# A change to a kernel

A Trainium2 kernel in raw Bass. Each change is traced through the code before it is run; then its result is given, and at the end why.

## The inputs

The reference program's inputs, by name, type and shape:

~~~text
x: float32 [256, 512]
src: int32 [8192]
dst: int32 [8192]
L0_gnn_W: float32 [512, 512]
L0_gnn_b: float32 [512]
L0_gnn_diffusion_weights: float32 [4]
L0_mix_w_qkv: float32 [1536, 512]
L0_mix_w_out: float32 [512, 512]
L0_mix_gamma: float32 [512]
L0_ffn_w_gating: float32 [512, 16]
L0_ffn_w1: float32 [16, 512, 64]
L0_ffn_w2: float32 [16, 64, 512]
L1_gnn_W1: float32 [512, 512]
L1_gnn_a_src1: float32 [8, 64]
L1_gnn_a_dst1: float32 [8, 64]
L1_gnn_b1: float32 [512]
L1_gnn_g1: float32 [512]
L1_gnn_beta1: float32 [512]
L1_gnn_W2: float32 [512, 512]
L1_gnn_a_src2: float32 [1, 512]
L1_gnn_a_dst2: float32 [1, 512]
L1_gnn_b2: float32 [512]
L1_gnn_g2: float32 [512]
L1_gnn_beta2: float32 [512]
L1_mix_W_qkv: float32 [512, 1536]
L1_mix_W_out: float32 [512, 512]
L1_mix_b_out: float32 [512]
L1_ffn_Wr: float32 [512, 8]
L1_ffn_br: float32 [8]
L1_ffn_W1: float32 [8, 512, 64]
L1_ffn_b1: float32 [8, 64]
L1_ffn_W2: float32 [8, 64, 512]
L1_ffn_b2: float32 [8, 512]
~~~

## The kernel

This version passes the check below. Parts that the changes do not touch are left out, as marked.

~~~python
import concourse.bass as bass
from concourse import mybir
from contextlib import ExitStack
def gps_two_layers(nc, A, out):
    f32, bf16, f32r = mybir.dt.float32, mybir.dt.bfloat16, mybir.dt.float32r
    i32, u32 = mybir.dt.int32, mybir.dt.uint32
    ALU, ACT, AX = mybir.AluOpType, mybir.ActivationFunctionType, mybir.AxisListType
    P = 128
    N, D = A["x"].shape
    T = N // P
    C = D // P
    EDGES = A["src"].shape[0]
    ET = EDGES // P
    H, HD = 8, 64
    STEPS = A["diffusion"].shape[0] - 1
    EXPERTS = (16, 8)
    FF = 64
    CAP0 = max(min(N, int(N * 2 * 2.0 / EXPERTS[0])), 4)
    CAP1 = max(1, -int(-1.25 * N * 2 // EXPERTS[1]))
    EPS, GATE_EPS = 1e-5, 1e-9
    SLOPE = 0.2
    BIG = 3.0e38
    FAR = 1.0e30
    FIELD_BITS = 12
    FIELD = float(1 << FIELD_BITS)
    ctx = ExitStack()
    with ctx:
        def sb(name, shape, dt=f32):
            return ctx.enter_context(nc.sbuf_tensor(name, shape, dt))
        def sem(name):
            return ctx.enter_context(nc.semaphore(name))
        UNIT, RAWS = 2 * D, 18
        raw = sb("raw", [P, RAWS, UNIT])
        ORDER = ["k0", "q0", "v0", "gnn0", "out0", "w1t", "w2t", "up0", "down0",
# ... lines 35 to 41 left out
        U = len(units)
        class Weight:
            def __init__(self, name):
                self.first, self.width = unit_of[name], A[name].shape[2]
                self.units = A[name].shape[1] * self.width // UNIT
            def unit(self, c):
                return self.first + c * self.width // UNIT
            def at(self, c, c0=0, c1=None):
                o = c * self.width + c0
                n = (self.width if c1 is None else c1) - c0
                return raw[:, (self.first + o // UNIT) % RAWS, o % UNIT:o % UNIT + n]
        ring = sb("ring", [P, 4 * 1024])
        RING = 20
# ... lines 55 to 58 left out
        w_router = sb("w_router", [P, C, EXPERTS[1]])
        row_names = ["b_gnn0", "gamma0", "b1", "g1", "beta1", "b2", "g2", "beta2", "b_out1"]
        rows = sb("rows", [P, len(row_names), D])
        row = {n: rows[:, i, :] for i, n in enumerate(row_names)}
        diffusion = sb("diffusion", [P, STEPS + 1])
        b_router = sb("b_router", [P, EXPERTS[1]])
# ... lines 65 to 71 left out
        before = sb("before", [P, P])
# ... lines 73 to 80 left out
        radix = sb("radix", [P, ET])
        xa = sb("xa", [P, T, D])
        xb = sb("xb", [P, T, D])
        xn = sb("xn", [P, T, D])
        xT = sb("xT", [P, C, N])
        q = sb("q", [P, T, D])
        v = sb("v", [P, T, D])
        ek = sb("ek", [P, T, D])
        ekT = sb("ekT", [P, C, N])
        qT = ekT
        yT = sb("yT", [P, C, N])
        ctxbd = sb("ctxbd", [P, C, P])
        hr = sb("hr", [P, T, D])
        sums_i = hr[:, 0, :].bitcast(i32).rearrange("p (g n) -> p g n", g=2)
        sums = hr[:, 1, :].rearrange("p (g n) -> p g n", g=2)
        steps = sb("steps", [P, N + 1])
        both_hi = sb("both_hi", [P, 2, T * D], f32r)
        both_lo = sb("both_lo", [P, 2, T * D], f32r)
        cur_hi = both_hi[:, :, :].rearrange("p i (t n) -> p i t n", t=T)
        cur_lo = both_lo[:, :, :].rearrange("p i (t n) -> p i t n", t=T)
        diffused = sb("diffused", [P, T, D])
        b_down1 = diffused[0:EXPERTS[1], 0, :]
        mixed = v
        count = sb("count", [P, T, N])
        countT = sb("countT", [P, T, N])
        linked = sb("linked", [P, T, N], f32r)
        far = sb("far", [P, T, N])
        iota_i = far[:, 0, :].bitcast(i32)
        edges_i = far[:, 1, 0:2 * ET].bitcast(i32).rearrange("p (a j) -> p a j", a=2)
        hx = sb("hx", [P, T, H, HD + 1])
        h2 = ek
        g_a = hr
        g_b = diffused
        x1g = xn
        A2 = 2 * H + 2
        wa = sb("wa", [P, C, A2])
        al = sb("al", [P, T, 2 * H])
        rows_hi = sb("rows_hi", [EXPERTS[0], 2, N], f32r)
        rows_lo = sb("rows_lo", [EXPERTS[0], 2, N], f32r)
        alT_hi, alT_lo = rows_hi[:, 1, :], rows_lo[:, 1, :]
        mT_hi, mT_lo = rows_hi[:, 0, :], rows_lo[:, 0, :]
        gateT_hi, gateT_lo = rows_hi[:, 1, :], rows_lo[:, 1, :]
        mx = sb("mx", [P, T, H])
        less = sb("less", [P, T, 2 * H])
        mz = less[:, :, 0:H]
        junk = [g[:, :, :].rearrange("p t (a n) -> p (t a) n", a=2) for g in (g_a, g_b)]
        attblk = sb("attblk", [P, C, 2 * H])
        stats = sb("stats", [P, T, 6])
        mv = sb("mv", [P, T, 2])
        veps = sb("veps", [P, T])
        rstd = sb("rstd", [P, T])
        kmax = sb("kmax", [P, C])
        ksum = sb("ksum", [P, C])
        kinv = sb("kinv", [P, C])
        qmax = sb("qmax", [P, T, H])
# ... lines 136 to 152 left out
        bank = [ctx.enter_context(nc.psum_tensor(f"bank{i}", [P, 512], f32)) for i in range(8)]
# ... lines 154 to 158 left out
        xT_full, xT_ready = sem("xT_full"), [sem("xT_ready0"), sem("xT_ready1")]
        k_full, kmax_ready, ekT_ready, ek_full, ek_ready = (sem(n) for n in
            ["k_full", "kmax_ready", "ekT_ready", "ek_full", "ek_ready"])
        q_full, q_shifted, q_exp, q_ready, qT_full, qT_ready = (sem(n) for n in
            ["q_full", "q_shifted", "q_exp", "q_ready", "qT_full", "qT_ready"])
        v_full, v_ready, ctx_full, ctx_ready = (sem(n) for n in
            ["v_full", "v_ready", "ctx_full", "ctx_ready"])
        yT_full, yT_ready, o_full, mix_ready = (sem(n) for n in
            ["yT_full", "yT_ready", "o_full", "mix_ready"])
# ... lines 168 to 189 left out
        dve_step, pool_step = sem("dve_step"), sem("pool_step")
# ... lines 191 to 196 left out
        def arrived(u):
            return raw_in[u % RAWS], 16 * (u // RAWS + 1)
        block = ctx.enter_context(nc.Block())
        def half(b, i, n=N):
            return bank[b][:, i * n:(i + 1) * n]
        @block.sync
        def _(sp):
            for t in range(T):
                sp.dma_start(xa[:, t, :], A["x"][t * P:(t + 1) * P, :]).then_inc(x_in[t], 16)
            def load(u0, u1):
                for u in range(u0, u1):
                    if u >= RAWS:
                        sp.wait_ge(*last_read[units[u - RAWS][0]])
                    sp.dma_start(raw[:, u % RAWS, :], units[u][1]).then_inc(raw_in[u % RAWS], 16)
# ... lines 211 to 214 left out
            for n in row_names:
                sp.dma_start(row[n], A[n].partition_broadcast(P)).then_inc(small_in, 16)
            sp.dma_start(b_router[:, :], A["b_router"].partition_broadcast(P)).then_inc(small_in, 16)
            sp.dma_start(b_up1[:, :], A["b_up1"]).then_inc(small_in, 16)
# ... lines 219 to 225 left out
            for t in range(T):
                sp.wait_ge(out_ready, t + 1)
                sp.dma_start(out[t * P:(t + 1) * P, :], xa[:, t, :]).then_inc(stored, 16)
            sp.wait_ge(stored, 16 * T)
        SMALLS = 16 * (2 + len(row_names) + 7)
        @block.gpsimd
        def _(pool):
            n = [0]
            def then(ins):
                n[0] += 1
                ins.then_inc(pool_step, 1)
                pool.wait_ge(pool_step, n[0])
            def fill(dst, base, pattern, cm):
                then(nc.gpsimd.affine_select(out=dst, in_=dst.bitcast(f32), compare_op=ALU.not_equal, fill=1.0,
                                             base=base, pattern=pattern, channel_multiplier=cm))
# ... lines 241 to 243 left out
            fill(ident[:, :], 0, [[-1, P]], 1)
            nc.gpsimd.memset(ctxbd[:, :, :], 0.0).then_inc(consts, 1)
            def roots(i):
                for t in range(T):
                    pool.wait_ge(var_ready, T * i + t + 1)
                    nc.gpsimd.tensor_tensor(rstd[:, t:t + 1], veps[:, t:t + 1], minus_half[:, t:t + 1], ALU.pow)\
                        .then_inc(rstd_ready, 1)
# ... lines 251 to 262 left out
            for a in range(2):
                then(nc.gpsimd.tensor_tensor(attblk[:, :, a * H:(a + 1) * H], headmask[:, :, :],
                                             att1[:, a, :].unsqueeze(2).broadcast_to([P, C, H]), ALU.mult))
            nc.gpsimd.memset(hx[:, :, :, HD:HD + 1], 1.0).then_inc(consts, 1)
            roots(1)
            roots(2)
# ... lines 269 to 275 left out
        def _(act):
            def copy(dst, src):
                return nc.scalar.activation(dst, src, ACT.Copy)
            def xT_part(i, b):
                act.wait_ge(xT_full, T * i + 1)
                if i:
                    act.wait_ge(*xT_read[i])
                copy(xT[:, :, 0:P], bank[b][:, :].rearrange("p (c n) -> p c n", c=C)).then_inc(xT_ready[0], 1)
            def mix_exps(L):
                for m in range(C):
                    act.wait_ge(kmax_ready, 2 * L + m // 2 + 1)
                    if L:
                        act.wait_ge(yT_full, 2)
                    nc.scalar.activation(ekT[:, m, :], half(4 + m // 2, m % 2), ACT.Exp,
                                         bias=kmax[:, m:m + 1], accum_out=ksum[:, m:m + 1]).then_inc(ekT_ready, 1)
            def mix_q(L):
                for t in range(T):
                    act.wait_ge(q_shifted, 2 * L + t + 1)
                    nc.scalar.activation(q[:, t, :], q[:, t, :], ACT.Exp).then_inc(q_exp, 1)
            def mix_v(L, banks, tiles=range(T)):
                for t in tiles:
                    act.wait_ge(v_full, 2 * L + t + 1)
                    if L:
                        act.wait_ge(ctx_full, 1)
                    copy(v[:, t, :], bank[banks[t]][:, :]).then_inc(v_ready, 1)
            def yT_part(L, banks, parts=range(2)):
                for j in parts:
                    act.wait_ge(yT_full, 2 * L + j + 1)
                    if L:
                        act.wait_ge(o_full, 2)
                    copy(yT[:, 2 * j:2 * j + 2, :], bank[banks[j]][:, :].rearrange("p (c n) -> p c n", c=2))\
                        .then_inc(yT_ready, 1)
            def gate_exp(L):
                act.wait_ge(shift_ready, L + 1)
                nc.scalar.activation(prob[:, :, 0:EXPERTS[L]], lg[:, :, 0:EXPERTS[L]], ACT.Exp)\
                    .then_inc(gexp_ready, 1)
            def elu(g, tiles=range(T)):
                for t in tiles:
                    act.wait_ge(y_ready, T * g + t + 1)
                    nc.scalar.activation(g_b[:, t, :], g_a[:, t, :], ACT.Exp).then_inc(elu_exp, 1)
            def diffuse(i, banks):
                for t in range(T):
                    act.wait_ge(step_full, T * i + t + 1)
                    nc.scalar.activation(cur_hi[:, (i + 1) % 2, t, :], bank[banks[t]][:, :], ACT.Copy,
                                         scale=degree[:, t:t + 1]).then_inc(cur_rounded, 1)
            def gateT_part(L, b):
                act.wait_ge(gateT_full, L + 1)
                copy(gateT_hi[0:EXPERTS[L], :], bank[b][0:EXPERTS[L], 0:N]).then_inc(gateT_rounded, 1)
            def steps_part(j0, j1):
                for j in range(j0 + 1, j1, 2):
                    if j >= RING:
                        act.wait_ge(onehot_used, j - RING + 1)
                    nc.scalar.activation(onehot[:, j % RING, P:P + N], iota_bf[:, :], ACT.Sign,
                                         bias=turn[:, j:j + 1]).then_inc(steps_ready, 1)
# ... lines 330 to 342 left out
            for t in range(T):
                act.wait_ge(ek_full, t + 1)
                copy(ek[:, t, :], bank[4 + t][:, :]).then_inc(ek_ready, 1)
            for j in range(2):
                act.wait_ge(qT_full, j + 1)
                copy(qT[:, 2 * j:2 * j + 2, :], bank[4 + j][:, :].rearrange("p (c n) -> p c n", c=2))\
                    .then_inc(qT_ready, 1)
            for t in range(T):
                act.wait_ge(hr_ready, t + 1)
                copy(cur_hi[:, 0, t, :], hr[:, t, :]).then_inc(cur_rounded, 1)
            yT_part(0, (4, 5))
            act.wait_ge(linked_ready, 2)
            copy(count[:, :, :], bank[3][:, :].rearrange("p (c n) -> p c n", c=T)).then_inc(count_ready, 1)
            act.wait_ge(degree_ready, 1)
            diffuse(0, (2, 7))
            diffuse(1, (3, 4))
            xT_part(1, 4)
            act.wait_ge(wa_full, 1)
            copy(wa[:, :, 0:2 * H], bank[6][:, 0:C * A2].rearrange("p (c n) -> p c n", c=C)[:, :, 0:2 * H])
            copy(wa[:, 0:3, 2 * H:A2], bank[6][:, 0:C * A2].rearrange("p (c n) -> p c n", c=C)[:, 0:3, 2 * H:A2])\
                .then_inc(wa_ready, 1)
            gate_exp(0)
# ... lines 365 to 369 left out
            def hx_part(t):
                act.wait_ge(hx_full, t + 1)
                copy(hx[:, t, :, 0:HD], bank[2 + t][:, :].rearrange("p (h n) -> p h n", h=H)).then_inc(hx_ready, 1)
            def alT_part(g, b):
                k = (2 * H, 2)[g]
                act.wait_ge(alT_full, g + 1)
                copy(alT_hi[0:k, :], bank[b][0:k, 0:N]).then_inc(alT_rounded, 1)
            def exp_weights(j):
                for s in range(T):
                    act.wait_ge(shifted, 2 * j + s + 1)
                    nc.scalar.activation(logit[:, s, 2 * j:2 * j + 2, :], logit[:, s, 2 * j:2 * j + 2, :],
                                         ACT.Exp).then_inc(exp_ready, 1)
            def edge_logits(j):
                act.wait_ge(dst_full, j + 1)
                for s in range(T):
                    for h in range(2):
                        hh = 2 * j + h
                        nc.scalar.activation(logit[:, s, hh, :], half((0, 6)[j % 2], h), ACT.Identity,
                                             bias=al[:, s, hh:hh + 1]).then_inc(z_ready, 1)
            act.wait_ge(wa_full, 2)
            copy(wa[:, 3, 2 * H:A2], bank[7][:, 3 * A2 + 2 * H:4 * A2]).then_inc(wa_ready, 1)
            xT_part(2, 4)
            alT_part(0, 6)
            hx_part(0)
            act.wait_ge(al_full, 1)
            copy(al[:, :, :], bank[4][:, N:N + T * 2 * H].rearrange("p (t n) -> p t n", t=T)).then_inc(al_ready, 1)
            hx_part(1)
            act.wait_ge(mT_full, 1)
            copy(mT_hi[:, :], bank[2][0:2 * H, 0:N]).then_inc(mT_rounded, 1)
            act.wait_ge(al_ready, 1)
            act.wait_ge(down_full, 2)
            edge_logits(0)
            edge_logits(1)
            exp_weights(0)
            edge_logits(2)
            exp_weights(1)
            edge_logits(3)
            mix_exps(1)
            exp_weights(2)
            exp_weights(3)
            mix_q(1)
            mix_v(1, (5, 4), (0,))
            mix_v(1, (5, 4), (1,))
            for t in range(T):
                act.wait_ge(ek_full, 2 + t + 1)
                copy(ek[:, t, :], bank[2 + t][:, :]).then_inc(ek_ready, 1)
            act.wait_ge(kinv_ready, 1)
            for m in range(C):
                act.wait_ge(qT_full, 2 + m // 2 + 1)
                nc.scalar.activation(qT[:, m, :], half(4 + m // 2, m % 2), ACT.Copy,
                                     scale=kinv[:, m:m + 1]).then_inc(qT_ready, 1)
            elu(0, (0,))
            act.wait_ge(ctx_full, 2)
            for r in range(2):
                p0, p1 = r * HD, (r + 1) * HD
                copy(ctxbd[p0:p1, :, p0:p1], bank[3][p0:p1, :].rearrange("p (m n) -> p m n", m=C)[:, :, p0:p1])\
                    .then_inc(ctx_ready, 1)
            elu(0, (1,))
            xT_part(3, 4)
            alT_part(1, 7)
            act.wait_ge(al_full, 2)
            copy(al[:, :, 0:2], bank[7][:, N:N + T * 2].rearrange("p (t a) -> p t a", t=T))\
                .then_inc(al_ready, 1)
            act.wait_ge(al_ready, 2)
            act.wait_ge(src_full, 5)
            for s in range(T):
                nc.scalar.activation(logit[:, s, 0, :], half(3, 0), ACT.Identity,
                                     bias=al[:, s, 0:1]).then_inc(z_ready, 1)
            act.wait_ge(mT_full, 2)
            copy(mT_hi[0:1, :], bank[6][0:1, 0:N]).then_inc(mT_rounded, 1)
            for s in range(T):
                act.wait_ge(shifted, 8 + s + 1)
                nc.scalar.activation(logit[:, s, 0, :], logit[:, s, 0, :], ACT.Exp).then_inc(exp_ready, 1)
            for t in range(T):
                act.wait_ge(hx_full, 2 + t + 1)
                copy(h2[:, t, :], bank[5 - t][:, :]).then_inc(hx_ready, 1)
            yT_part(1, (5, 4))
            elu(1)
            xT_part(4, 3)
            gate_exp(1)
            act.wait_ge(gexp_ready, 2)
            for m in range(C):
                if m == 2:
                    gateT_part(1, 7)
                act.wait_ge(up_full, 4 + m // 2 + 1)
                nc.scalar.activation(hid[:, m, :], half(m // 2, m % 2), ACT.Gelu, bias=b_up1[:, m:m + 1])\
                    .then_inc(up_ready, 1)
        @block.vector
        def _(dve):
            n = [0]
            V = nc.vector
            def go(ins):
                n[0] += 1
                ins.then_inc(dve_step, 1)
                return ins
            def settle(but=0):
                dve.wait_ge(dve_step, n[0] - but)
            def variance(i, t, src):
                go(V.bn_stats(stats[:, t, :], src))
                settle()
                go(V.bn_aggr(mv[:, t, :], stats[:, t, :]))
                settle()
                if i:
                    dve.wait_ge(rstd_ready, T * (i - 1) + t + 1)
                V.tensor_scalar(veps[:, t:t + 1], mv[:, t, 1:2], EPS, None, ALU.add).then_inc(var_ready, 1)
# ... lines 475 to 487 left out
            def norm_rows(i, dst, src, t):
                dve.wait_ge(rstd_ready, T * i + t + 1)
                V.tensor_scalar(dst, src, mv[:, t, 0:1], rstd[:, t:t + 1], ALU.subtract, ALU.mult)\
                    .then_inc(xn_ready, 1)
            def xT_part(i, b):
                dve.wait_ge(xT_full, T * i + 2)
                if i:
                    dve.wait_ge(*xT_read[i])
                V.tensor_copy(xT[:, :, P:2 * P], bank[b][:, :].rearrange("p (c n) -> p c n", c=C))\
                    .then_inc(xT_ready[1], 1)
            def k_max(L, parts=range(2)):
                for j in parts:
                    dve.wait_ge(k_full, 2 * L + j + 1)
                    V.tensor_reduce(kmax[:, 2 * j:2 * j + 2], bank[4 + j][:, :].rearrange("p (c n) -> p c n", c=2),
                                    AX.X, ALU.max, negate=True).then_inc(kmax_ready, 1)
            def bc(a, shape):
                return a.unsqueeze(len(a.shape)).broadcast_to(shape)
            def q_shift(L, banks):
                def src(t):
                    return bank[banks[t]][:, :].rearrange("p (h n) -> p h n", h=H)
                for t in range(T):
                    dve.wait_ge(q_full, 2 * L + t + 1)
                    go(V.tensor_reduce(qmax[:, t, :], src(t), AX.X, ALU.max))
                for t in range(T):
                    settle(T - 1 - t)
                    V.tensor_tensor(q[:, t, :].rearrange("p (h n) -> p h n", h=H), src(t),
                                    bc(qmax[:, t, :], [P, H, HD]), ALU.subtract).then_inc(q_shifted, 1)
            def q_norm(L):
                qh = q[:, :, :].rearrange("p t (h n) -> p t h n", h=H)
# ... lines 517 to 525 left out
                for t in range(T):
                    V.tensor_tensor(qh[:, t], qh[:, t], bc(qsum[:, t, :], [P, H, HD]), ALU.mult).then_inc(q_ready, 1)
            def context(b):
                dve.wait_ge(ekT_ready, 4)
                go(V.reciprocal(kinv[:, :], ksum[:, :]))
                settle()
                dve.wait_ge(ctx_full, 1)
                dve.wait_ge(consts, 1)
                for r in range(2):
                    p0, p1 = r * HD, (r + 1) * HD
                    src = bank[b][p0:p1, :].rearrange("p (m n) -> p m n", m=C)[:, :, p0:p1]
                    V.tensor_tensor(ctxbd[p0:p1, :, p0:p1], src, bc(kinv[p0:p1, :], [HD, C, HD]), ALU.mult)\
                        .then_inc(ctx_ready, 1)
            def gates(L, b, pb):
                E = EXPERTS[L]
# ... lines 541 to 543 left out
                def pairs(a):
                    return a[:, :, 0:2 * E].rearrange("p t (a e) -> p t a e", a=2)
# ... lines 546 to 558 left out
                def largest(k, p):
                    settle()
                    for t in range(T):
                        go(V.max(top[:, k, t, :], p(t)))
                    for t in range(T):
                        settle(T - 1)
                        go(V.max_index(top_i[:, k, t, :], top[:, k, t, :], p(t)))
                    settle()
# ... lines 567 to 586 left out
                def normed(dst, src):
                    go(V.scalar_tensor_tensor(total[:, :], src[:, :, 0], GATE_EPS, src[:, :, 1], ALU.add, ALU.add))
                    settle()
                    go(V.reciprocal(total[:, :], total[:, :]))
                    settle()
                    go(V.tensor_tensor(dst, src, bc(total[:, :], [P, T, 2]), ALU.mult))
# ... lines 593 to 622 left out
            def gateT_part(L, b):
                E = EXPERTS[L]
                dve.wait_ge(gateT_rounded, L + 1)
                V.tensor_tensor(gateT_lo[0:E, :], bank[b][0:E, 0:N], gateT_hi[0:E, :].bitcast(f32), ALU.subtract)\
                    .then_inc(gateT_ready, 1)
            def gate_hidden(L, banks):
                pairs = 4 if L == 0 else 2
                def scaled(j):
                    dve.wait_ge(up_ready, 8 * L + 2 * j + 2)
                    dve.wait_ge(spread_full, 4 * L + j + 1)
                    two = slice(2 * j, 2 * j + 2)
                    V.tensor_tensor(hid[:, two, :], hid[:, two, :],
                                    bank[banks[j]][:, :].rearrange("p (c n) -> p c n", c=2), ALU.mult)\
                        .then_inc(gated, 1)
                for j in range(pairs):
                    scaled(j)
# ... lines 639 to 658 left out
            def onehots(j0, j1):
                for j in range(j0, j1):
                    if j >= RING:
                        dve.wait_ge(onehot_used, j - RING + 1)
                    ins = V.tensor_scalar(onehot[:, j % RING, 0:P], iota_bf[:, 0:P], edges[:, 0, j:j + 1],
                                          radix[:, j:j + 1], ALU.is_equal, ALU.mult)
                    if j % 2 == 0:
                        ins = V.tensor_scalar(onehot[:, j % RING, P:P + N], iota_bf[:, :], edges[:, 1, j:j + 1], None,
                                              ALU.is_equal)
                    ins.then_inc(onehot_ready, 1)
# ... lines 669 to 703 left out
            def hidden_rows(t):
                dve.wait_ge(h_full, t + 1)
                V.tensor_tensor(hr[:, t, :], bank[t][:, :], row["b_gnn0"], ALU.add).then_inc(hr_ready, 1)
            hidden_rows(0)
            context(6)
# ... lines 709 to 735 left out
            STEPB = ((2, 7), (3, 4), (2, 7))
            def diffuse(i):
                settle()
                for t in range(T):
                    src = bank[STEPB[i][t]][:, :]
                    if i < STEPS - 1:
                        dve.wait_ge(cur_rounded, T * (i + 1) + t + 1)
                        V.scalar_tensor_tensor(cur_lo[:, (i + 1) % 2, t, :], src, degree[:, t:t + 1],
                                               cur_hi[:, (i + 1) % 2, t, :].bitcast(f32), ALU.mult, ALU.subtract)\
                            .then_inc(cur_ready, 1)
                for t in range(T):
                    add_step(i, t)
            def add_step(i, t):
                dve.wait_ge(step_full, T * i + t + 1)
                V.scalar_tensor_tensor(diffused[:, t, :], bank[STEPB[i][t]][:, :], degree_w[:, i, t:t + 1],
                                       diffused[:, t, :], ALU.mult, ALU.add).then_inc(step_read, 1)
            def mixture(t):
                dve.wait_ge(o_full, t + 1)
                variance(1, t, bank[t][:, :])
                go(V.scalar_tensor_tensor(mixed[:, t, :], bank[t][:, :], mv[:, t, 0:1], row["gamma0"],
                                          ALU.subtract, ALU.mult))
                settle()
                dve.wait_ge(rstd_ready, T + t + 1)
                V.scalar_tensor_tensor(mixed[:, t, :], mixed[:, t, :], rstd[:, t:t + 1], xa[:, t, :],
                                       ALU.mult, ALU.add).then_inc(mix_ready, 1)
# ... lines 761 to 767 left out
            def residual(t):
                dve.wait_ge(step_read, 4 + t + 1)
                go(V.scalar_tensor_tensor(xb[:, t, :], diffused[:, t, :], 0.0, mixed[:, t, :], ALU.max, ALU.add))
                settle()
                variance(2, t, xb[:, t, :])
# ... lines 773 to 798 left out
            def alT_part(g, b):
                k = (2 * H, 2)[g]
                dve.wait_ge(alT_rounded, g + 1)
                V.tensor_tensor(alT_lo[0:k, :], bank[b][0:k, 0:N], alT_hi[0:k, :].bitcast(f32), ALU.subtract)\
                    .then_inc(alT_ready, 1)
            alT_part(0, 6)
            PAIR = (0, 1, 6, 7)
# ... lines 806 to 828 left out
            def less_max(j):
                dve.wait_ge(max_full, j + 1)
                for s in range(T):
                    for h in range(2):
                        dve.wait_ge(z_ready, 4 * j + 2 * s + h + 1)
                        hh = 2 * j + h
                        z = logit[:, s, hh, :]
                        ins = V.scalar_tensor_tensor(z, half((1, 7)[j % 2], h), al_slope[:, s, hh:hh + 1], z,
                                                     ALU.add, ALU.max)
                    ins.then_inc(shifted, 1)
            def edge_weights(j):
                for s in range(T):
                    dve.wait_ge(exp_ready, 2 * j + s + 1)
                    z = logit[:, s, 2 * j:2 * j + 2, :]
                    V.scalar_tensor_tensor(z, z, BIG, countT[:, s:s + 1, :].broadcast_to([P, 2, N]), ALU.min, ALU.mult)\
                        .then_inc(weight_ready, 1)
# ... lines 845 to 861 left out
            def gat_norm(g, i):
                gg, beta = (("g1", "beta1"), ("g2", "beta2"))[g]
                variances(i, lambda t: g_a[:, t, :])
                for t in range(T):
                    go(V.scalar_tensor_tensor(g_a[:, t, :], g_a[:, t, :], mv[:, t, 0:1], row[gg],
                                              ALU.subtract, ALU.mult))
                for t in range(T):
                    settle(T - 1 - t)
                    dve.wait_ge(rstd_ready, T * i + t + 1)
                    V.scalar_tensor_tensor(g_a[:, t, :], g_a[:, t, :], rstd[:, t:t + 1], row[beta],
                                           ALU.mult, ALU.add).then_inc(y_ready, 1)
            def elu(g, dst, base, work, then):
                for t in range(T):
                    dve.wait_ge(y_ready, T * g + t + 1)
                    go(V.scalar_tensor_tensor(work[:, t, :], g_a[:, t, :], 0.0, base(t), ALU.max, ALU.add))
                for t in range(T):
                    settle()
                    dve.wait_ge(elu_exp, T * g + t + 1)
                    then(V.scalar_tensor_tensor(dst[:, t, :], g_b[:, t, :], 1.0, work[:, t, :], ALU.min, ALU.add))
            AGG = ((0, 6), (1, 7))
            def divided(u):
                def src(t):
                    return bank[AGG[t][u]][:, 0:4 * (HD + 1)].rearrange("p (h n) -> p h n", h=4)
                heads, cols = slice(4 * u, 4 * u + 4), slice(4 * u * HD, 4 * (u + 1) * HD)
                for t in range(T):
                    dve.wait_ge(agg_full, 2 * u + t + 1)
                    go(V.reciprocal(mx[:, t, heads], src(t)[:, :, HD]))
                for t in range(T):
                    settle(T - 1)
                    go(V.tensor_tensor(g_a[:, t, cols].rearrange("p (h n) -> p h n", h=4), src(t)[:, :, 0:HD],
                                       bc(mx[:, t, heads], [P, 4, HD]), ALU.mult))
                for t in range(T):
                    settle(T - 1)
                    go(V.tensor_tensor(g_a[:, t, cols], g_a[:, t, cols], row["b1"][:, cols], ALU.add))
            q_norm(1)
            divided(0)
            divided(1)
            gat_norm(0, 4)
            dve.wait_ge(xn_less_one, 1)
            elu(0, x1g, lambda t: xn[:, t, :], xn, lambda ins: ins.then_inc(xn_ready, 1))
            xT_part(3, 3)
            alT_part(1, 7)
            dve.wait_ge(src_full, 5)
            for t in range(T):
                go(V.tensor_tensor_reduce(out=junk[0][:, t, :], in0=half(2, 0), in1=far[:, t, :],
                                          scale=1.0, scalar=-BIG, op0=ALU.add, op1=ALU.max, accum_out=mx[:, t, 0:1]))
            dve.wait_ge(al_ready, 2)
            settle()
            go(V.tensor_tensor(mx[:, :, 0:1], mx[:, :, 0:1], al[:, :, 1:2], ALU.add))
            settle()
            V.scalar_tensor_tensor(mz[:, :, 0:1], mx[:, :, 0:1], SLOPE, mx[:, :, 0:1], ALU.mult, ALU.max)\
                .then_inc(max_ready, 1)
            dve.wait_ge(z_ready, 18)
            z = logit[:, :, 0, :]
            go(V.scalar_tensor_tensor(z, z, SLOPE, z, ALU.mult, ALU.max))
            settle()
            dve.wait_ge(mT_rounded, 2)
            V.tensor_tensor(mT_lo[0:1, :], bank[6][0:1, 0:N], mT_hi[0:1, :].bitcast(f32), ALU.subtract)\
                .then_inc(mT_ready, 1)
            dve.wait_ge(max_full, 5)
            for s in range(T):
                V.tensor_tensor(logit[:, s, 0, :], logit[:, s, 0, :], half(7, 0), ALU.subtract).then_inc(shifted, 1)
            for s in range(T):
                dve.wait_ge(exp_ready, 8 + s + 1)
                V.scalar_tensor_tensor(logit[:, s, 0, :], logit[:, s, 0, :], BIG, countT[:, s, :], ALU.min, ALU.mult)\
                    .then_inc(weight_ready, 1)
            go(V.scalar_tensor_tensor(mixed[:, :, :], x1g[:, :, :], -1.0, xa[:, :, :], ALU.add, ALU.add))
            settle()
            go(V.tensor_tensor(mixed[:, :, :], mixed[:, :, :], row["b_out1"].unsqueeze(1).broadcast_to([P, T, D]),
                               ALU.add))
            dve.wait_ge(sum_full, 1)
            for t in range(T):
                go(V.reciprocal(mx[:, t, 1:2], bank[(2, 6)[t]][:, 0:1]))
            settle()
            def scaled(t):
                dve.wait_ge(agg_full, 4 + t + 1)
                go(V.scalar_tensor_tensor(g_a[:, t, :], bank[(3, 7)[t]][:, :], mx[:, t, 1:2], row["b2"],
                                          ALU.mult, ALU.add))
            def centred(t):
                go(V.scalar_tensor_tensor(g_a[:, t, :], g_a[:, t, :], mv[:, t, 0:1], row["g2"],
                                          ALU.subtract, ALU.mult))
                settle()
            def normal(t):
                dve.wait_ge(rstd_ready, T * 5 + t + 1)
                V.scalar_tensor_tensor(g_a[:, t, :], g_a[:, t, :], rstd[:, t:t + 1], row["beta2"],
                                       ALU.mult, ALU.add).then_inc(y_ready, 1)
            def positive(t):
                dve.wait_ge(y_ready, T + t + 1)
                go(V.scalar_tensor_tensor(mixed[:, t, :], g_a[:, t, :], 0.0, mixed[:, t, :], ALU.max, ALU.add))
            def negative(t):
                settle()
                dve.wait_ge(elu_exp, T + t + 1)
                go(V.scalar_tensor_tensor(mixed[:, t, :], g_b[:, t, :], 1.0, mixed[:, t, :], ALU.min, ALU.add))
            def summed(t):
                settle()
                dve.wait_ge(o_full, 2 + t + 1)
                go(V.tensor_tensor(xb[:, t, :], bank[t][:, :], mixed[:, t, :], ALU.add))
                settle()
                variance(6, t, xb[:, t, :])
            scaled(0)
            settle()
            variance(5, 0, g_a[:, 0, :])
            scaled(1)
            centred(0)
            normal(0)
            variance(5, 1, g_a[:, 1, :])
            centred(1)
            positive(0)
            normal(1)
            negative(0)
            summed(0)
            positive(1)
            negative(1)
            norm_rows(6, xn[:, 0, :], xb[:, 0, :], 0)
            summed(1)
            norm_rows(6, xn[:, 1, :], xb[:, 1, :], 1)
            xT_part(4, 4)
            gates(1, 5, 6)
            gateT_part(1, 7)
            gate_hidden(1, (2, 5))
            for t in range(T):
                dve.wait_ge(down_full, 2 + t + 1)
                V.tensor_tensor(xa[:, t, :], bank[3 + t][:, :], xb[:, t, :], ALU.add).then_inc(out_ready, 1)
        @block.tensor
        def _(pe):
            mm = nc.tensor.matmul
            def product(dst, lhs, rhs, k):
                for c in range(k):
                    ins = mm(dst, lhs(c), rhs(c), start=c == 0, stop=c == k - 1)
                return ins
            def xT_at(c, t=None):
                return xT[:, c, :] if t is None else xT[:, c, t * P:(t + 1) * P]
            def weights_in(w):
                for u in range(w.first, w.first + w.units):
                    pe.wait_ge(*arrived(u))
            def xT_made(i, src, banks, tiles=range(T)):
                for t in tiles:
                    pe.wait_ge(xn_ready, T * i + t + 1)
                    for c in range(C):
                        ins = nc.tensor.transpose(bank[banks[t]][:, c * P:(c + 1) * P], src[:, t, c * P:(c + 1) * P],
                                                  ident[:, :])
                    ins.then_inc(xT_full, 1)
            def rows_of(name, banks, full, i, tiles=range(T)):
                w = Weight(name)
                for t in tiles:
                    pe.wait_ge(xT_ready[t], i + 1)
                    for c in range(C):
                        if t == 0:
                            pe.wait_ge(*arrived(w.unit(c)))
                        ins = mm(bank[banks[t]][:, :], xT_at(c, t), w.at(c), start=c == 0, stop=c == C - 1)
                    ins.then_inc(full, 1)
            def k_of(name, full, i, parts=range(C)):
                w = Weight(name)
                for t in range(T):
                    pe.wait_ge(xT_ready[t], i + 1)
                for m in parts:
                    for c in range(C):
                        pe.wait_ge(*arrived(w.unit(c)))
                        ins = mm(half(4 + m // 2, m % 2), w.at(c, m * P, (m + 1) * P), xT_at(c),
                                 start=c == 0, stop=c == C - 1)
                    if m % 2:
                        ins.then_inc(full, 1)
            def ek_made(L, banks):
                for t in range(T):
                    for m in range(C):
                        ins = nc.tensor.transpose(bank[banks[t]][:, m * P:(m + 1) * P], ekT[:, m, t * P:(t + 1) * P],
                                                  ident[:, :])
                    ins.then_inc(ek_full, 1)
            def qT_made(banks):
                for j in range(2):
                    for m in (2 * j, 2 * j + 1):
                        for t in range(T):
                            o = (m % 2) * N + t * P
                            ins = nc.tensor.transpose(bank[banks[j]][:, o:o + P], q[:, t, m * P:(m + 1) * P],
                                                      ident[:, :])
                    ins.then_inc(qT_full, 1)
            def context(b):
                for m in range(C):
                    cols = slice(m * P, (m + 1) * P)
                    ins = product(bank[b][:, cols], lambda t: ek[:, t, cols], lambda t: v[:, t, cols], T)
                ins.then_inc(ctx_full, 1)
            def yT_made(L, banks):
                for m in range(C):
                    ins = mm(half(banks[m // 2], m % 2), ctxbd[:, m, :], qT[:, m, :], start=True, stop=True)
                    if m % 2:
                        ins.then_inc(yT_full, 1)
            def attn_out(name, t):
                w = Weight(name)
                weights_in(w)
                for m in range(C):
                    ins = mm(bank[t][:, :], yT[:, m, t * P:(t + 1) * P], w.at(m), start=m == 0,
                             stop=m == C - 1)
                return ins
            def selected(dst, selector, rows_hi, rows_lo):
                mm(dst, selector, rows_hi, start=True, stop=False)
                return mm(dst, selector, rows_lo, start=False, stop=True)
            def positions(L, b):
                E2 = 2 * EXPERTS[L]
                E = EXPERTS[L]
                pe.wait_ge(masks_ready, L + 1)
                mm(bank[b][:, 0:E2], before[:, :], mask[:, 0, 0:E2], start=True, stop=True)
                mm(bank[b][:, E2:2 * E2], ones[:, :], mask[:, 0, 0:E2], start=True, stop=False)
                mm(bank[b][:, E2:2 * E2], before[:, :], mask[:, 1, 0:E2], start=False, stop=True)
                mm(bank[b][:, 2 * E2:2 * E2 + E], ones[:, :], mask[:, 0, 0:E], start=True, stop=False)
                mm(bank[b][:, 2 * E2:2 * E2 + E], ones[:, :], mask[:, 1, 0:E], start=False, stop=True)\
                    .then_inc(pos_full, 1)
            def gate_rows(L, b):
                E = EXPERTS[L]
                pe.wait_ge(gate_ready, L + 1)
                for t in range(T):
                    ins = nc.tensor.transpose(bank[b][0:E, t * P:(t + 1) * P], gate[:, t, 0:E], ident[:, :])
                ins.then_inc(gateT_full, 1)
            def gate_spread(L, banks):
                E = EXPERTS[L]
                pe.wait_ge(gateT_ready, L + 1)
                for m in range(len(banks) * 2):
                    ins = selected(half(banks[m // 2], m % 2), spread[0:E, m, :, :].rearrange("p a f -> p (a f)"),
                                   gateT_hi[0:E, :], gateT_lo[0:E, :])
                    if m % 2:
                        ins.then_inc(spread_full, 1)
            def up(name, m0, m1, part=range(C)):
                w = Weight(name)
                weights_in(w)
                for m in range(m0, m1):
                    for c in part:
                        ins = mm(half(m // 2, m % 2), w.at(c, m * P, (m + 1) * P), xT_at(c),
                                 start=c == 0, stop=c == C - 1)
                    if m % 2 and C - 1 in part:
                        ins.then_inc(up_full, 1)
            def down(name, t, dst, k, L, opened, part=None):
                w = Weight(name)
                cols = slice(t * P, (t + 1) * P)
                for m in part or range(k):
                    if t == 0:
                        pe.wait_ge(gated, 4 * L + m // 2 + 1)
                        pe.wait_ge(*arrived(w.unit(m)))
                    ins = mm(dst, hid[:, m, cols], w.at(m), start=m == 0 and not opened, stop=m == k - 1)
                if m == k - 1:
                    ins.then_inc(down_full, 1)
            def narrow_rows(dst, w, i):
                for t in range(T):
                    pe.wait_ge(xT_ready[t], i + 1)
                return product(dst, w, xT_at, C)
            def logits(b, L, i, tiles=range(T)):
                E = EXPERTS[L]
                for t in tiles:
                    pe.wait_ge(xT_ready[t], i + 1)
                    ins = product(bank[b][:, N + t * E:N + (t + 1) * E], lambda c: xT_at(c, t),
                                  lambda c: (w_router if L else w_gate)[:, c, 0:E], C)
                if t == T - 1:
                    ins.then_inc(logits_full, 1)
            def attention_weights(g, b, kc):
                w = Weight(("w1t", "w2t")[g])
                weights_in(w)
                o = kc * A2 + (2 * H if g else 0)
                return product(bank[b][:, o:o + (2 if g else 2 * H)], lambda m: w.at(m, kc * P, (kc + 1) * P),
                               (lambda m: att2[:, :, m]) if g else (lambda m: attblk[:, m, :]), C)
            def idle_turns(b, count):
                for _ in range(count):
                    mm(half(b, 0), iota_bf[:, 0:P], iota_bf[:, :], start=True, stop=True)
# ... lines 1122 to 1127 left out
            def counts(j0, j1):
                for j in range(j0, j1):
                    pe.wait_ge(onehot_ready, j + 1)
                    if j % 2:
                        pe.wait_ge(steps_ready, j // 2 + 1)
                    ins = mm(half(2 + j % 2, 0), onehot[:, j % RING, 0:P], onehot[:, j % RING, P:P + N],
                             start=j < 2, stop=j >= ET - 2)
                    if j < ET - 1:
                        ins.then_inc(onehot_used, 1)
                return ins
# ... lines 1138 to 1147 left out
            pe.wait_ge(q_ready, 2)
            pe.wait_ge(ek_ready, 2)
            qT_made((4, 5))
            pe.wait_ge(v_ready, 2)
# ... lines 1152 to 1158 left out
            ins.then_inc(count_full, 1)
            pe.wait_ge(ctx_ready, 2)
            pe.wait_ge(qT_ready, 2)
            yT_made(0, (4, 5))
            pe.wait_ge(small_in, SMALLS)
            attention_weights(1, 6, 0)
            def diffuse(i, banks):
                for t in range(T):
                    for s in range(T):
                        adj = linked[:, s, t * P:(t + 1) * P]
                        mm(bank[banks[t]][:, :], adj, cur_hi[:, i % 2, s, :], start=s == 0, stop=False)
                        ins = mm(bank[banks[t]][:, :], adj, cur_lo[:, i % 2, s, :], start=False, stop=s == T - 1)
                    ins.then_inc(step_full, 1)
# ... lines 1172 to 1223 left out
            def node_rows(g, b, i):
                k, o = ((2 * H, 0), (2, 2 * H))[g]
                narrow_rows(bank[b][0:k, 0:N], lambda c: wa[:, c, o:o + k], i).then_inc(alT_full, 1)
            def node_terms(g, b):
                k = (2 * H, 2)[g]
                for t in range(T):
                    dst, cols = bank[b][:, N + t * k:N + (t + 1) * k], slice(t * P, (t + 1) * P)
                    mm(dst, alT_hi[0:k, cols], pick[0:k, 0:k, 0], start=True, stop=False)
                    ins = mm(dst, alT_lo[0:k, cols], pick[0:k, 0:k, 0], start=False, stop=True)
                ins.then_inc(al_full, 1)
# ... lines 1234 to 1238 left out
            PAIR = (0, 1, 6, 7)
            def broadcast(b, row, rows_hi, rows_lo, full):
                for h in range(2):
                    ins = selected(half(b, h), pick[:, row + h, :], rows_hi, rows_lo)
                ins.then_inc(full, 1)
            pe.wait_ge(alT_ready, 1)
# ... lines 1245 to 1260 left out
            def target_rows(j):
                if j >= 2:
                    pe.wait_ge(shifted, 2 * (j - 2) + 2)
                broadcast((0, 6)[j % 2], 2 * j, mT_hi, mT_lo, dst_full)
                broadcast((1, 7)[j % 2], H + 2 * j, mT_hi, mT_lo, max_full)
# ... lines 1266 to 1276 left out
                ins = mm(bank[2][:, :], xT_at(c, 0), q1.at(c), start=False, stop=c == 3)
            ins.then_inc(q_full, 1)
            pe.wait_ge(hx_ready, 2)
            rows_of("q1", (2, 3), q_full, 2, (1,))
            pe.wait_ge(ekT_ready, 8)
            rows_of("v1", (5, 4), v_full, 2, (0,))
            AGG = ((0, 6), (1, 7))
            def aggregate(u):
                pe.wait_ge(weight_ready, 4 * u + 4)
                pe.wait_ge(shifted, 2 * u + 6)
                for t in range(T):
                    for h in range(4 * u, 4 * u + 4):
                        o = (h % 4) * (HD + 1)
                        ins = product(bank[AGG[t][u]][:, o:o + HD + 1],
                                      lambda s: logit[:, s, h, t * P:(t + 1) * P], lambda s: hx[:, s, h, :], T)
                    ins.then_inc(agg_full, 1)
            aggregate(0)
            aggregate(1)
            rows_of("v1", (5, 4), v_full, 2, (1,))
            pe.wait_ge(q_shifted, 4)
            ek_made(1, (2, 3))
            pe.wait_ge(q_ready, 4)
            pe.wait_ge(v_ready, 4)
            qT_made((4, 5))
            pe.wait_ge(ek_ready, 4)
            context(3)
            pe.wait_ge(qT_ready, 2 + C)
            xT_made(3, x1g, (4, 3), (0,))
            pe.wait_ge(ctx_ready, 4)
            xT_made(3, x1g, (4, 3), (1,))
            node_rows(1, 7, 3)
            gat2 = Weight("gat2")
            weights_in(gat2)
            mm(bank[5][:, :], xT_at(0, 0), gat2.at(0), start=True, stop=False)
            pe.wait_ge(alT_ready, 2)
            for a in range(2):
                ins = selected(half((2, 3)[a], 0), pick[0:2, a, :], alT_hi[0:2, :], alT_lo[0:2, :])
            ins.then_inc(src_full, 1)
            node_terms(1, 7)
            mm(bank[5][:, :], xT_at(1, 0), gat2.at(1), start=False, stop=False)
            pe.wait_ge(max_ready, 6)
            for t in range(T):
                ins = nc.tensor.transpose(bank[6][0:1, t * P:(t + 1) * P], mz[:, t, 0:1], ident[:, :])
            ins.then_inc(mT_full, 1)
            for c in (2, 3):
                ins = mm(bank[5][:, :], xT_at(c, 0), gat2.at(c), start=False, stop=c == 3)
            ins.then_inc(hx_full, 1)
            pe.wait_ge(mT_ready, 2)
            selected(half(7, 0), pick[0:1, 0, :], mT_hi[0:1, :], mT_lo[0:1, :]).then_inc(max_full, 1)
            rows_of("gat2", (5, 4), hx_full, 3, (1,))
            pe.wait_ge(weight_ready, 10)
            for t in range(T):
                ins = product(bank[(2, 6)[t]][:, 0:1], lambda s: logit[:, s, 0, t * P:(t + 1) * P],
                              lambda s: ones[:, 0:1], T)
            ins.then_inc(sum_full, 1)
            pe.wait_ge(hx_ready, 4)
            for t in range(T):
                product(bank[(3, 7)[t]][:, :], lambda s: logit[:, s, 0, t * P:(t + 1) * P], lambda s: h2[:, s, :], T)\
                    .then_inc(agg_full, 1)
            yT_made(1, (5, 4))
            idle_turns(0, 6)
            pe.wait_ge(yT_ready, 4)
            for t in range(T):
                attn_out("out1", t).then_inc(o_full, 1)
            idle_turns(4, 8)
            xT_made(4, xn, (3, 4), (0,))
            idle_turns(4, 24)
            xT_made(4, xn, (3, 4), (1,))
            idle_turns(6, 5)
            logits(5, 1, 4)
            up("up1", 0, 2)
            up("up1", 2, 3, (0, 1))
            positions(1, 6)
            up("up1", 2, 3, (2, 3))
            up("up1", 3, C, (0, 1))
            up("up1", 3, C, (2, 3))
            idle_turns(2, 12)
            gate_rows(1, 7)
            idle_turns(2, 6)
            gate_spread(1, (2, 5))
            pe.wait_ge(b_down_ready, 1)
            for t in range(T):
                dst = bank[3 + t][:, :]
                cols = slice(t * P, (t + 1) * P)
# ... lines 1361 to 1367 left out
def _chunks(a):
    c = a.shape[0] // 128
    return a.reshape(c, 128, -1).transpose(1, 0, 2)
def kernel(**inputs):
# ... lines 1372 to 1379 left out
    def experts_in(w):
        return _chunks(w.transpose(1, 0, 2).reshape(w.shape[1], -1))
    def experts_out(w):
        return _chunks(w.reshape(-1, w.shape[2]))
    def column(v):
        return v.reshape(-1, 128).T
    arrays = {
# ... lines 1387 to 1398 left out
        "k1": _chunks(wk1), "q1": _chunks(wq1), "v1": _chunks(wv1),
        "out1": _chunks(a["L1_mix_W_out"]), "b_out1": a["L1_mix_b_out"],
        "router": _chunks(a["L1_ffn_Wr"]), "b_router": a["L1_ffn_br"],
        "up1": experts_in(a["L1_ffn_W1"]), "b_up1": column(a["L1_ffn_b1"]),
# ... lines 1403 to 1406 left out
    aps = {k: nc.dram_tensor("in_" + k, v.shape, mybir.dt.from_np(v.dtype), kind="ExternalInput").ap()
           for k, v in arrays.items()}
    out = nc.dram_tensor("out", a["x"].shape, mybir.dt.from_np(a["x"].dtype), kind="ExternalOutput").ap()
# ... lines 1410 to 1413 left out
~~~

## The check

Each version is built for the chip and then run in the instruction-level simulator with its race detector on. The run must end, and the outputs must be finite and agree with the reference within bounds. A version can fail by a data race, a semaphore race, a deadlock, NaN or inf, wrong values, a read of memory that it has not written, or a refusal by the build. The simulator fills memory that was never written with NaN and refuses most reads of bytes that still belong to an earlier tile. The race detector takes semaphore waits and drains, with what follows from them, as order. Queue order serves between TensorE's matmuls and transposes, except in the row-tile case below; on another engine it does not order a compute instruction's write after an earlier compute instruction's read, whatever the distance. It also counts as data races, when nothing orders them, two engines on one PSUM bank and 32-partition quadrant, reads included; two matmuls from different row tiles of one tiling mode into one bank and quadrant; and two Pool instructions in which different Q7 cores both read or both write the same 16 partitions, the cores being counted from each operand's start partition. A wait on an engine's compute instruction covers its earlier compute instructions. Most reads of SBUF or PSUM bytes last written under another tensor's name are refused, padding included.

## Change 1, to the kernel above

~~~diff
--- before.py
+++ after.py
@@ -108,7 +108,7 @@
         iota_i = far[:, 0, :].bitcast(i32)
         edges_i = far[:, 1, 0:2 * ET].bitcast(i32).rearrange("p (a j) -> p a j", a=2)
         hx = sb("hx", [P, T, H, HD + 1])
-        h2 = ek
+        h2 = hx[:, :, :, :].rearrange("p t h n -> p t (h n)")[:, :, 0:D]
         g_a = hr
         g_b = diffused
         x1g = xn
@@ -419,11 +419,6 @@
                 nc.scalar.activation(qT[:, m, :], half(4 + m // 2, m % 2), ACT.Copy,
                                      scale=kinv[:, m:m + 1]).then_inc(qT_ready, 1)
             elu(0, (0,))
-            act.wait_ge(ctx_full, 2)
-            for r in range(2):
-                p0, p1 = r * HD, (r + 1) * HD
-                copy(ctxbd[p0:p1, :, p0:p1], bank[3][p0:p1, :].rearrange("p (m n) -> p m n", m=C)[:, :, p0:p1])\
-                    .then_inc(ctx_ready, 1)
             elu(0, (1,))
             xT_part(3, 4)
             alT_part(1, 7)
@@ -443,6 +438,11 @@
             for t in range(T):
                 act.wait_ge(hx_full, 2 + t + 1)
                 copy(h2[:, t, :], bank[5 - t][:, :]).then_inc(hx_ready, 1)
+            act.wait_ge(ctx_full, 2)
+            for r in range(2):
+                p0, p1 = r * HD, (r + 1) * HD
+                copy(ctxbd[p0:p1, :, p0:p1], bank[4][p0:p1, :].rearrange("p (m n) -> p m n", m=C)[:, :, p0:p1])\
+                    .then_inc(ctx_ready, 1)
             yT_part(1, (5, 4))
             elu(1)
             xT_part(4, 3)
@@ -925,9 +925,9 @@
                 dve.wait_ge(exp_ready, 8 + s + 1)
                 V.scalar_tensor_tensor(logit[:, s, 0, :], logit[:, s, 0, :], BIG, countT[:, s, :], ALU.min, ALU.mult)\
                     .then_inc(weight_ready, 1)
-            go(V.scalar_tensor_tensor(mixed[:, :, :], x1g[:, :, :], -1.0, xa[:, :, :], ALU.add, ALU.add))
-            settle()
-            go(V.tensor_tensor(mixed[:, :, :], mixed[:, :, :], row["b_out1"].unsqueeze(1).broadcast_to([P, T, D]),
+            go(V.scalar_tensor_tensor(q[:, :, :], x1g[:, :, :], -1.0, xa[:, :, :], ALU.add, ALU.add))
+            settle()
+            go(V.tensor_tensor(q[:, :, :], q[:, :, :], row["b_out1"].unsqueeze(1).broadcast_to([P, T, D]),
                                ALU.add))
             dve.wait_ge(sum_full, 1)
             for t in range(T):
@@ -947,15 +947,15 @@
                                        ALU.mult, ALU.add).then_inc(y_ready, 1)
             def positive(t):
                 dve.wait_ge(y_ready, T + t + 1)
-                go(V.scalar_tensor_tensor(mixed[:, t, :], g_a[:, t, :], 0.0, mixed[:, t, :], ALU.max, ALU.add))
+                go(V.scalar_tensor_tensor(q[:, t, :], g_a[:, t, :], 0.0, q[:, t, :], ALU.max, ALU.add))
             def negative(t):
                 settle()
                 dve.wait_ge(elu_exp, T + t + 1)
-                go(V.scalar_tensor_tensor(mixed[:, t, :], g_b[:, t, :], 1.0, mixed[:, t, :], ALU.min, ALU.add))
+                go(V.scalar_tensor_tensor(q[:, t, :], g_b[:, t, :], 1.0, q[:, t, :], ALU.min, ALU.add))
             def summed(t):
                 settle()
                 dve.wait_ge(o_full, 2 + t + 1)
-                go(V.tensor_tensor(xb[:, t, :], bank[t][:, :], mixed[:, t, :], ALU.add))
+                go(V.tensor_tensor(xb[:, t, :], bank[t][:, :], q[:, t, :], ALU.add))
                 settle()
                 variance(6, t, xb[:, t, :])
             scaled(0)
@@ -1298,11 +1298,9 @@
             pe.wait_ge(q_ready, 4)
             pe.wait_ge(v_ready, 4)
             qT_made((4, 5))
-            pe.wait_ge(ek_ready, 4)
-            context(3)
             pe.wait_ge(qT_ready, 2 + C)
             xT_made(3, x1g, (4, 3), (0,))
-            pe.wait_ge(ctx_ready, 4)
+            pe.wait_ge(ek_ready, 4)
             xT_made(3, x1g, (4, 3), (1,))
             node_rows(1, 7, 3)
             gat2 = Weight("gat2")
@@ -1333,6 +1331,9 @@
             for t in range(T):
                 product(bank[(3, 7)[t]][:, :], lambda s: logit[:, s, 0, t * P:(t + 1) * P], lambda s: h2[:, s, :], T)\
                     .then_inc(agg_full, 1)
+            context(4)
+            idle_turns(0, 6)
+            pe.wait_ge(ctx_ready, 4)
             yT_made(1, (5, 4))
             idle_turns(0, 6)
             pe.wait_ge(yT_ready, 4)
~~~

### Trace

1. Hunks, in order.
 - `h2` moves from `ek` to a view of `hx`: [P, T, 520] cut to 512 columns.
 - ACT loses the layer-1 block that waits `ctx_full` 2 and copies bank 3 into `ctxbd`. It returns after the `h2` copies, reading bank 4.
 - DVE replaces `mixed` (which is `v`) by `q` in the final sums, `positive`, `negative` and `summed`.
 - PE loses `context(3)` and the `ctx_ready` 4 wait before the second `xT_made(3, ...)`; the `ek_ready` 4 wait moves there.
 - PE gains `context(4)`, `idle_turns(0, 6)` and the `ctx_ready` 4 wait before `yT_made(1, (5, 4))`.

2. Shape of the new `h2`. `hx` is [128, 2, 8, 65] f32, so `(h n)` merges with unit step into 520, and `[:, :, 0:D]` leaves 512 contiguous elements. Row t starts at element 520t, byte 2080t, which is 4-byte aligned. The PE operand `h2[:, s, :]` is 128 partitions by 512 f32, giving one bank of output. ACT's destination has the same plain shape. No space is added.

3. Does ACT overwrite `hx` while layer-1 aggregation still reads it? The readers are `lambda s: hx[:, s, h, :]` in `aggregate(0)` and `aggregate(1)`. PE then issues `xT_made(3, ...)` and the `gat2` matmuls, and only `ins.then_inc(hx_full, 1)` brings `hx_full` to 3. ACT's first copy waits `hx_full` 3, its second 4. The Trainium skill's TensorE page says matmuls start and complete in program order, and a wait on an engine's compute instruction covers its earlier compute instructions, so both aggregates are done.

4. Do the earlier writes to `hx` stand in order with the new ones? `hx_part(0)` and `hx_part(1)` are ACT writes with `hx_ready` 1 and 2. PE passes `pe.wait_ge(hx_ready, 2)` before the aggregates, and ACT later waits on PE's `hx_full` 3, so a semaphore chain separates the two sets. The ones from Pool's `hx[:, :, :, HD:HD + 1]` memset are overwritten in part (flat columns 64, 129, up to 454 lie below 512). PE read them in the aggregates. The printed lines do not show PE's wait on that memset, but the aggregate's read already needs it. No later code reads `hx` as ones: layer 2 takes its sums from `ones[:, 0:1]`.

5. Are all bytes read through `h2` written? Copies t = 0 and 1 read banks 5 and 4 and fill 512 columns each; PE waits `hx_ready` 4 and reads the same columns under the name `hx`. Columns 512 to 519 are not read.

6. Removing the early ACT block takes away the `ctx_full` 2 wait before `elu(0, (1,))`. What leaned on it? `elu` writes `g_b` behind `y_ready`, which is independent. `xT_part(3, 4)` writes `xT` after `xT_full` 7 and `xT_read[3]`. That pair's definition is left out, so the value is not guessed; but `xT_full` 7 comes from PE transposes issued after `rows_of("v1", ..., (1,))`, the last layer-1 reader of `xT` visible, so the wait covers those reads. The DVE half waits `xT_full` 8 likewise.

7. Bank 3 before the second `xT_made(3, ...)`. The last readers are ACT's `copy(ek[:, t, :], bank[2 + t][:, :])`, t = 1 being bank 3, with `ek_ready` 4. The moved `pe.wait_ge(ek_ready, 4)` stands directly before the transposes into bank 3. Bank 4, written by the first transposes, was last read by `qT` copies m = 0, 1; `qT_ready` 2 + 4 = 6 covers them and bank 5.

8. Bank 2 and bank 3 for the `src_full` matmuls: PE waits `alT_ready` 2, a DVE increment issued after DVE's `xT_part(3, 3)` read of bank 3. Bank 2's `ek` reader is covered by `ek_ready` 4. Closed.

9. Do `ek` and `v` survive until `context(4)`? Layer-1 `ek` is written by ACT and `h2` no longer aliases it. `v` is written by `mix_v(1, ...)`; the late `mixed` writes that would have destroyed it now go to `q`. `mixed` remains in layer 0 only. PE has waited `ek_ready` 4 and `v_ready` 4.

10. Is `q` free when DVE writes `x1g - 1 + xa` into it? Its last PE reader is `qT_made((4, 5))`, issued before the `src_full` matmuls. DVE has passed `dve.wait_ge(src_full, 5)`. PE also waited `q_ready` 4 before that, so DVE's own earlier reads and writes of `q` in `q_norm(1)` are ordered through PE, as is ACT's `q_exp` work before them. The order does not rest on DVE's queue.

11. Order inside DVE on `q`: the first op is followed by `settle()`; the bias add by reciprocals and another `settle()`. `positive(0)` comes later, and `negative` and `summed` each begin with `settle()`. `summed` takes one PSUM input and one SBUF input, a legal pair. `q` is [P, T, D] f32, as `v` was.

12. Bank 4 at `context(4)`. It last held the `gat2` t = 1 rows, which ACT reads by `bank[5 - t]`, `hx_ready` 4. PE waited `hx_ready` 4 before the aggregation products. The output is four 128-column groups, each with its own start and stop pair, closed before the next opens. DVE touches bank 4 only at `xT_part(4, 4)`, far later.

13. `ctxbd` and semaphores. `ctx_full` goes 1 to 2 here; ACT waits 2, so `yT_made(0, ...)`, the earlier PE reader of `ctxbd`, is complete. The zero off-diagonal blocks are untouched. `ctx_ready` has two DVE increments, which PE's earlier wait for 2 consumed, then two ACT increments to 4. `yT_made(1, (5, 4))` rewrites bank 4 only after ACT's reads finished.

14. `idle_turns(0, 6)` writes bank 0 while ACT reads bank 4 and DVE reads banks 2, 6, 3, 7. Bank 0's last reader was DVE's `divided(0)`; PE passed `alT_ready` 2, later on DVE. No shared bank.

15. Can the new order lock? PE: `hx_ready` 4, products, `context(4)`, wait `ctx_ready` 4. ACT: `h2` copies, wait `ctx_full` 2, two copies, then `yT_part` waits `yT_full` 3. Each wait's source precedes it. PE's wait on `xn_ready` 8 needs `elu_exp` 2, which ACT gives without `ctx_full` now.

16. Weighing. No fault was found. The riskiest new access is ACT's write of `h2` over `hx`, closed by `act.wait_ge(hx_full, 2 + t + 1)`; next is DVE's write of `q`, closed by `dve.wait_ge(src_full, 5)`. The remaining doubt lies in left-out definitions such as `xT_read` and `last_read`. The forecast is a pass.

Verdict before the run: it passes the check (chance of passing: 90 in 100).

### Result

The version passed the check. It also gave the right result on a Trainium2 chip.

## Why change 1 passed

A near version failed with a data race:

~~~text
RaceCondition: Single-core race (core 0)
READ(v) without proper synchronization with prior op WRITE(v) which is DVE instruction #351, but this READ is only synchronized with DVE instructions through #349.
Prior Instruction I-1112 : DVE TensorTensor wait:S[dve_step]>=127 out=[dt.float32@v_set:[[1024, 128], [1, 1024]]] in=[dt.float32@v_set:[[1024, 128], [1, 1024]], dt.float32@rows_set+4096:[[4608, 128], [0, 2], [1, 512]]] op=AluOpType.add  update:S[dve_step]++1
[cut]
~~~

From that version to this one:

~~~diff
--- before.py
+++ after.py
@@ -109,5 +109,5 @@
         edges_i = far[:, 1, 0:2 * ET].bitcast(i32).rearrange("p (a j) -> p a j", a=2)
         hx = sb("hx", [P, T, H, HD + 1])
-        h2 = ek
+        h2 = hx[:, :, :, :].rearrange("p t h n -> p t (h n)")[:, :, 0:D]
         g_a = hr
         g_b = diffused
@@ -926,7 +926,7 @@
                 V.scalar_tensor_tensor(logit[:, s, 0, :], logit[:, s, 0, :], BIG, countT[:, s, :], ALU.min, ALU.mult)\
                     .then_inc(weight_ready, 1)
-            go(V.scalar_tensor_tensor(mixed[:, :, :], x1g[:, :, :], -1.0, xa[:, :, :], ALU.add, ALU.add))
-            settle()
-            go(V.tensor_tensor(mixed[:, :, :], mixed[:, :, :], row["b_out1"].unsqueeze(1).broadcast_to([P, T, D]),
+            go(V.scalar_tensor_tensor(q[:, :, :], x1g[:, :, :], -1.0, xa[:, :, :], ALU.add, ALU.add))
+            settle()
+            go(V.tensor_tensor(q[:, :, :], q[:, :, :], row["b_out1"].unsqueeze(1).broadcast_to([P, T, D]),
                                ALU.add))
             dve.wait_ge(sum_full, 1)
@@ -948,13 +948,13 @@
             def positive(t):
                 dve.wait_ge(y_ready, T + t + 1)
-                go(V.scalar_tensor_tensor(mixed[:, t, :], g_a[:, t, :], 0.0, mixed[:, t, :], ALU.max, ALU.add))
+                go(V.scalar_tensor_tensor(q[:, t, :], g_a[:, t, :], 0.0, q[:, t, :], ALU.max, ALU.add))
             def negative(t):
                 settle()
                 dve.wait_ge(elu_exp, T + t + 1)
-                go(V.scalar_tensor_tensor(mixed[:, t, :], g_b[:, t, :], 1.0, mixed[:, t, :], ALU.min, ALU.add))
+                go(V.scalar_tensor_tensor(q[:, t, :], g_b[:, t, :], 1.0, q[:, t, :], ALU.min, ALU.add))
             def summed(t):
                 settle()
                 dve.wait_ge(o_full, 2 + t + 1)
-                go(V.tensor_tensor(xb[:, t, :], bank[t][:, :], mixed[:, t, :], ALU.add))
+                go(V.tensor_tensor(xb[:, t, :], bank[t][:, :], q[:, t, :], ALU.add))
                 settle()
                 variance(6, t, xb[:, t, :])
~~~

The change moves layer 1's `context` product to a point after the aggregation products, so its operands `ek` and `v` must live longer. That is where it could most easily break. The old code put the final sums in `mixed`, and `mixed = v`; it also put the layer-2 rows in `h2 = ek`.

The near version kept both aliases. Its message names DVE's `TensorTensor` that adds a `rows` slice to `v` in place, which is the `row["b_out1"]` addition on `mixed`. The reader of `v` is ordered only after DVE instruction #349, while that write is #351. The message as printed shows no reader, but the code leaves only PE's `context(4)`, through `rhs` `v[:, t, cols]`: PE's last wait on DVE before it is `weight_ready` 10, raised two DVE instructions before that write, while DVE's own later reads of `mixed` follow a `settle()`. Beyond the race, the product could have taken sums in place of values, and with `h2 = ek` it would have taken layer-2 rows in place of `ek`, since PE waits `hx_ready` 4 before it.

Here the sums go to `q`. Its last PE reader, `qT_made((4, 5))`, precedes the matmuls that raise `src_full`, and DVE passes `dve.wait_ge(src_full, 5)` before it writes `q`. The rows go to `hx`, whose last readers, the aggregates, precede the increment that `act.wait_ge(hx_full, 2 + t + 1)` waits for.

The deciding rule, from the check and the message, is that a read on another engine than the writer's needs a semaphore path from the last write of its bytes. In the original order `ctx_ready` 4 preceded `src_full`, so the early `context(3)` was finished.

The trace in hindsight. The forecast was right. Step 9 decided it: `ek` and `v` must survive until `context(4)`, and the `mixed` writes that would destroy `v` now go to `q`; step 10 closes `q`.

False: step 12's "DVE touches bank 4 only at `xT_part(4, 4)`". The closing loop also reads `bank[3 + t]`, which is bank 4 at t = 1, but that is later still, so the conclusion stands.

Step 4 says of the memset that printed lines "do not show PE's wait"; the order of that write against ACT's new one was left to the passing run, which settles it in the simulator. Step 6 left the unprinted `xT_read` open and argued from `xT_full`; the pass agrees with it.

To carry over. When a product is moved later in a raw Bass kernel, follow every alias of its operands and check that no write under another Python name, such as `mixed` for `v` or `h2` for `ek`, falls between their last producer and the new read. For each buffer that takes over those writes, find the wait that covers its own last reader.
